# A change to a kernel

A Trainium2 kernel in raw Bass. Each change is traced through the code before it is run; then its result is given, and at the end why.

## The inputs

The reference program's inputs, by name, type and shape:

~~~text
x: float32 [8, 1024, 128]
adj: int32 [8, 1024, 1024]
L0_gnn_W: float32 [128, 128]
L0_gnn_a: float32 [256, 1]
L0_ffn_gamma: float32 [128]
L0_ffn_beta: float32 [128]
L0_ffn_Wr: float32 [128, 8]
L0_ffn_br: float32 [8]
L0_ffn_W1: float32 [8, 128, 256]
L0_ffn_b1: float32 [8, 256]
L0_ffn_W2: float32 [8, 256, 128]
L0_ffn_b2: float32 [8, 128]
L1_gnn_a0: float32 [128]
L1_gnn_a1: float32 [128]
L1_gnn_a2: float32 [128]
L1_gnn_a3: float32 [128]
L1_ffn_Wr: float32 [128, 8]
L1_ffn_br: float32 [8]
L1_ffn_W1: float32 [8, 128, 128]
L1_ffn_b1: float32 [8, 128]
L1_ffn_g1: float32 [8, 128]
L1_ffn_be1: float32 [8, 128]
L1_ffn_m1: float32 [8, 128]
L1_ffn_v1: float32 [8, 128]
L1_ffn_W2: float32 [8, 128, 128]
L1_ffn_b2: float32 [8, 128]
L1_ffn_g2: float32 [8, 128]
L1_ffn_be2: float32 [8, 128]
L1_ffn_m2: float32 [8, 128]
L1_ffn_v2: float32 [8, 128]
L1_ffn_Wo: float32 [8, 128, 128]
L1_ffn_bo: float32 [8, 128]
~~~

## The kernel

This version passes the check below. Parts that the changes do not touch are left out, as marked.

~~~python
from contextlib import ExitStack
from itertools import accumulate
import concourse.bass as bass
from concourse import mybir
F32 = mybir.dt.float32
BF16 = mybir.dt.bfloat16
I32 = mybir.dt.int32
ALU = mybir.AluOpType
ACT = mybir.ActivationFunctionType
AX_X = mybir.AxisListType.X
P = 128
# ... lines 12 to 18 stand in the diff
    def __init__(self):
        self.base, self.n = 0, 0
    def next(self):
        self.n += 1
        return self.base + self.n
    def now(self):
        return self.base + self.n
    def loop(self, turn, per):
        self.start, self.per = self.base + self.n, per
        self.base, self.n = self.start + turn * per, 0
    def end(self, turns):
        assert self.n == self.per, (self.n, self.per)
        self.base, self.n = self.start + turns * self.per, 0
def wait(eng, sem, value):
    if not isinstance(value, int) or value > 0:
        eng.wait_ge(sem, value)
def reached(n, k):
    return not isinstance(n, int) or n >= k
def program(nc, x, adj, p, out):
    B, N, D = x.shape
    NT = N // P
    E = p["L0_ffn_W1"].shape[0]
    HID = p["L0_ffn_W1"].shape[2]
    HC = HID // P
    assert D == P and N == 2 * HALF and HID == 2 * P and E * HID == 2 * N and E * P == N and N == NT * P
    with ExitStack() as whole:
        sems = []
        def sem(name):
            sems.append(name)
            return whole.enter_context(nc.semaphore(name))
        def sb(name, shape, dt=F32, ctx=whole):
            return ctx.enter_context(nc.sbuf_tensor(name, shape, dt))
        X = sb("X", [P, B * N])
        ident = sb("ident", [P, P])
        identb = sb("identb", [P, P], BF16)
        blockI = sb("blockI", [P, P], BF16)
        ones = sb("ones", [P, P], BF16)
        pick = sb("pick", [P, E * P], BF16)
        minus_half = sb("minus_half", [P, B * NT])
        eps_all = sb("eps_all", [P, B * NT])
        half8, eps8 = minus_half[:, 0:NT], eps_all[:, 0:NT]
        order = sb("order", [P, E])
        WIDE = P + 2 + E
        Wg = sb("Wg", [P, WIDE])
        gb = sb("gb", [P, 2])
        W1 = sb("W1", [P, E * HID])
        W2 = sb("W2", [P, E * HC * P])
        Wr0 = sb("Wr0", [P, E])
        br0 = sb("br0", [P, E])
        b20 = sb("b20", [P, E * P])
        V1 = sb("V1", [P, E * P])
        V2 = sb("V2", [P, E * P])
        Vo = sb("Vo", [P, E * P])
        Wr1 = sb("Wr1", [P, E])
        br1 = sb("br1", [P, E])
        bo1 = sb("bo1", [E, P])
        names = ([("L0_ffn_b1", E * HC), ("L0_ffn_gamma", 1), ("L0_ffn_beta", 1)]
# ... lines 76 to 186 left out
        WHOLE, PART = HALF, HALF // 2
        EARLY = 12
        WHOLES = -(-(2 * B * N - E * (WHOLE - 1)) // WHOLE)
        NR = 2 * B * N // PART + E - 1 - 2 * WHOLES
# ... lines 191 to 195 left out
        BLOCK = WHOLE
        SEATS = B * N + BLOCK
        SPARE = E * SEATS
        sorted_x = nc.dram_tensor("sorted_x", [E * SEATS + BLOCK, P], F32).ap()
        CLEARED = -(-(2 * WHOLES + NR) * PART // BLOCK)
        sorted_y = nc.dram_tensor("sorted_y", [CLEARED * BLOCK, P], F32).ap()
        def tiles_of(k):
            return (WHOLE if k < WHOLES else PART) // P
        assert P % E == 0 and P // E * BLOCK >= B * N
        zero = sb("zero", [P, BLOCK])
# ... lines 206 to 215 left out
        TAKEN, TO_READY, UNTIL_READY = 5, 10, 11
        with ExitStack() as ctx:
# ... lines 218 to 242 left out
            before = tile("before", [P, P], BF16)
# ... lines 244 to 271 left out
            (lg_ps, lg_read, dd_ready, share_ready, ch_ready, rk_ps, rk_read, at_ready, cstep, masks, table_step,
             tail_ready, tails, zero_ready, before_ready) = (sem("b_" + n) for n in (
                 "lg_ps", "lg_read", "dd_ready", "share_ready", "ch_ready", "rk_ps", "rk_read", "at_ready", "const_step",
                 "masks", "table_step", "tail_ready", "tails", "zero_ready",
# ... lines 276 to 283 left out
            sizes = {"XB": 3 * BLOCK, "XT": 2 * BLOCK, "W1E": 2 * HID, "W2E": 2 * HC * P, "B1E": 2 * HC, "ST": NT * 6,
# ... lines 285 to 288 left out
            XB = part("XB").rearrange("p (k t d) -> p k t d", k=3, t=4)
            XBP = part("XB").rearrange("p (k t d) -> p k t d", k=6, t=2)
            XT, W1E, W2E, B1E, RS0 = (part(n).rearrange("p (k n) -> p k n", k=2) for n in ("XT", "W1E", "W2E", "B1E", "RS"))
            ST0, MV0 = (part(n).rearrange("p (t n) -> p t n", t=NT) for n in ("ST", "MV"))
            assert ends["RS"] <= HELD and RING * BLOCK == HELD and HC * BLOCK == N
            YB = NMW[:, HELD:2 * HELD].rearrange("p (k t d) -> p k t d", k=RING, t=4)
            GE = R4[:, :, :].rearrange("p q (c n) -> p q c n", c=HC)
            bN, bU, bY = ([t[:, h * HALF:(h + 1) * HALF] for h in range(2)] for t in (T[0], T[1], O))
            XP = [m[:, :] for m in M]
            turned, xt_ready, w1_ready, w2_ready, u_ready, ge_ready, out_ready, yb_ready = (sem("bb_" + n) for n in (
                "turned", "xt_ready", "w1_ready", "w2_ready", "u_ready", "g_ready", "y_ready", "yb_ready"))
            xb_loaded = [sem(f"bb_xb_loaded{q}") for q in range(3)]
            part_loaded = adj_loaded[0:6]
            def rows_in(k):
                return XB[:, k % 3, :, :] if k < WHOLES else XBP[:, (k - WHOLES + 2) % 6, :, :]
            def rows_sem(k):
                return xb_loaded[k % 3] if k < WHOLES else part_loaded[(k - WHOLES) % 6]
            def rows_due(k):
                if k < WHOLES:
                    return 16 * (k // 3 + 1)
                return 16 * (B + (k - WHOLES) // 6 + 1)
            x0_step, x0_done = sem("bb_x0_step"), sem("bb_x0_done")
            X0_MEANS, X0_ROOT, X0_NORM, X0_TURNED, X0_READ = 1, 3, 5, 7, 9
            JOIN, NORM, TURN, LATE, ROWS_STEP = 24, 35, 37, 17, 2 * E + 1
            OTHERS, ROWS_FROM = RING + 1, RING + 1
            assert HC == 2 and NB == 46 and NT == 8 and ROWS_FROM + E < 18 and WHOLES == 25 and EARLY + 16 - 4 <= 24 <= JOIN and RING + E // 2 == EARLY == RING + 4
            assert JOIN + NT + 1 < NORM and TURN + 3 < NB
            block = ctx.enter_context(nc.Block(no_gpsimd_drain=True))
            THIRD = [(0, 3), (3, 6), (6, 8)]
            MH = [M[0], M[1], M[0]]
            def rows(b, t):
                return X[:, (b * NT + t) * P:(b * NT + t + 1) * P]
            def masks_due(eng, b, t):
                if t < BY_VECTOR:
                    eng.wait_ge(nm_ready, b * BY_VECTOR + t + 1)
                else:
                    eng.wait_ge(nma_ready, b * (NT - BY_VECTOR) + t - BY_VECTOR + 1)
            @block.sync
            def _(sp):
                def load(b):
                    for t in range(NT):
                        masks_due(sp, b - 1, t)
                        sp.dma_start(ADJ[:, t, :], adj[b, t * P:(t + 1) * P, :]).then_inc(adj_loaded[t], 16)
                def load_x(b):
                    sp.dma_start(X[:, b * N:(b + 1) * N].rearrange("p (t d) -> p t d", t=NT),
                                 x[b].rearrange("(t p) d -> p t d", p=P)).then_inc(x_loaded[b % 4], 16)
                def keep(b):
                    masks_due(sp, b, BY_VECTOR - 1)
                    masks_due(sp, b, NT - 1)
                    if b >= 1:
                        sp.wait_ge(kept, 16 * b)
                    sp.dma_start(kept_masks[b, :, :], NM[:, b % 2, :, :].rearrange("p t n -> p (t n)")).then_inc(kept, 16)
                load_x(1)
                load_x(2)
                load(1)
                load_x(3)
                keep(0)
                v = zero[:, :].rearrange("p (t d) -> p t d", d=P)
                sp.wait_ge(zero_ready, 1)
                def clear(blocks):
                    for k in blocks:
                        sp.dma_start(sorted_y[k * BLOCK:(k + 1) * BLOCK, :].rearrange("(p t) d -> p t d", p=P), v
                                     ).then_inc(tails, 16)
                for b in range(2, B):
                    load(b)
                    if b + 2 < B:
                        load_x(b + 2)
                    keep(b - 1)
                    if b == 3:
                        for dst, src in loads:
                            sp.dma_start(dst, src).then_inc(par_loaded, 16)
                    clear(range((b - 2) * CLEARED // (B - 2), (b - 1) * CLEARED // (B - 2)))
                keep(LAST)
                sp.wait_ge(kept, 16 * B)
                for b in range(1, LAST - 1):
                    for h in range(2):
                        sp.wait_ge(x_added[h], b + 1)
                    sp.dma_start(kept_x[b, :, :], X[:, b * N:(b + 1) * N]).then_inc(kept, 16)
                sp.dma_start(sorted_x[SPARE:SPARE + BLOCK, :].rearrange("(p t) d -> p t d", p=P), v).then_inc(tails, 16)
                sp.wait_ge(tails, 16 * (1 + CLEARED))
                sp.sem_inc(tail_rows, SENT_ALL - 16 * E)
                def tail_row(e):
                    sp.wait_ge(tail_ready, 1)
                    row = sp.value_load(tail[0:1, e:e + 1], min_val=e * SEATS, max_val=e * SEATS + B * N)
                    sp.dma_start(sorted_x[bass.ds(row, BLOCK), :].rearrange("(p t) d -> p t d", p=P), v).then_inc(tail_rows, 16)
                part_rows_at = {}
                def row_at(name, table, k, most):
                    if k < WHOLES:
                        return sp.value_load(table[0:1, k:k + 1], min_val=0, max_val=most)
                    if (k - WHOLES) % 3 == 0:
                        _, three = nc.values_load_multi_w_load_instructions(table[0:1, k:k + 3], engines=[mybir.EngineType.SP],
                                                                            min_val=0, max_val=most)
                        for i in range(3):
                            part_rows_at[name, k + i] = three[i]
                    return part_rows_at.pop((name, k))
                def load_block(k):
                    if k >= WHOLES + 6:
                        sp.wait_ge(turned, k - 5)
                    elif k >= WHOLES:
                        sp.wait_ge(turned, WHOLES - 2 + (k - WHOLES) // 2)
                    elif k >= 3:
                        sp.wait_ge(turned, k - 2)
                    row = row_at("from", FROM, k, SPARE)
                    if k == 0:
                        for q in range(2):
                            sp.wait_ge(sent[q], SENT_LOW)
                    if k == WHOLES:
                        for q in range(2):
                            sp.wait_ge(sent[q], SENT_ALL)
                        sp.wait_ge(tail_rows, SENT_ALL)
                    elif EARLY <= k < WHOLES:
                        need = sp.value_load(NEED[0:1, k:k + 1], min_val=SENT_LOW, max_val=SENT_ALL)
                        for q in range(2):
                            sp.wait_ge(sent[q], need)
                        sp.wait_ge(tail_rows, need)
                    sp.dma_start(rows_in(k), sorted_x[bass.ds(row, tiles_of(k) * P), :].rearrange("(p t) d -> p t d", p=P)
                                 ).then_inc(rows_sem(k), 16)
                def store(k):
                    row = row_at("to", TO, k, (CLEARED - 1) * BLOCK)
                    sp.wait_ge(yb_ready, k + 1)
                    if k >= 2:
                        sp.wait_ge(yb_stored[k % 2], 16 * (k // 2))
                    sp.dma_start(sorted_y[bass.ds(row, tiles_of(k) * P), :].rearrange("(p t) d -> p t d", p=P),
                                 YB[:, k % RING, 0:tiles_of(k), :]).then_inc(yb_stored[k % 2], 16)
                def late(n):
                    w, e = n // 4, n % 4 * 2
                    if n == 0:
                        for q in range(2):
                            sp.wait_ge(sent[q], SENT_ALL)
                    if w < 3:
                        dst, src = late_loads[w]
                        sp.dma_start(dst[:, e:e + 2, :], src[:, e:e + 2, :]).then_inc(late_loaded, 16)
                    elif w == 3:
                        sp.dma_start(mask0[:, e * HALF:(e + 2) * HALF], kept_masks[0, :, e * HALF:(e + 2) * HALF]
                                     ).then_inc(late_loaded, 16)
                sp.wait_ge(t_ready, LAST * NT)
                sp.wait_ge(table_step, TAKEN)
                for k in range(NB):
                    load_block(k)
                    if RING <= k < RING + E // 2:
                        tail_row(k - RING)
                    if k == RING:
                        sp.wait_ge(table_step, TO_READY)
# ... lines 432 to 446 left out
            def _(pool):
# ... lines 448 to 551 left out
                def gather(b, t):
                    for k in range(2):
                        col = b * 2 * NT + k * NT + t
                        g_.indirect_dma_start((y0, y1)[b][:, k * NT + t, :], None, sorted_y,
# ... lines 556 to 564 left out
                pool.wait_ge(table_step, UNTIL_READY)
# ... lines 566 to 570 left out
                    pool.wait_ge(turned, 18 + t // 2)
                    gather(0, t)
                pool.wait_ge(x0_done, X0_MEANS)
                g_.tensor_tensor(RS0[:, 0, :], MV0[:, :, 1], eps8, ALU.add).then_inc(x0_done, 1)
                pool.wait_ge(x0_done, X0_MEANS + 1)
                g_.tensor_tensor(RS0[:, 1, :], RS0[:, 0, :], half8, ALU.pow).then_inc(x0_done, 1)
                for q in range(2):
                    stored = pool.value_load(UNTIL[0:1, 2 + q:3 + q], min_val=16 * EARLY // 2, max_val=16 * ((NB + 1 - q) // 2))
                    hold(pool, yb_stored[q], stored)
                pool.wait_ge(early, 16 * 2 * NT)
                for t in range(NT):
                    if 40 + t <= NB:
                        pool.wait_ge(turned, 40 + t)
                    if t < NT - 2:
                        gather(1, t)
            @block.tensor
            def _(pe):
                def turn_x(b, h):
                    pe.wait_ge(x_loaded[b % 4], 16 * (b // 4 + 1))
                    if h == 0:
                        if b >= 1:
                            pe.wait_ge(h_ready[2], b)
                        if b >= 3 and not late_rank(b - 1):
                            pe.wait_ge(rk_read, b - 2)
                    elif b >= 1:
                        pe.wait_ge(f1r_ready, b)
                        if b == PCOL + 2:
                            pe.wait_ge(pcol_step, 2)
                    for t in range(4 * h, 4 * h + 4):
                        i = pe.transpose(M[h][:, t % 4 * P:(t % 4 + 1) * P], rows(b, t), ident[:, :])
                    i.then_inc(xnt_ps[h], 1)
                def project(b, k):
                    pe.wait_ge(xnt_ready[k > 0], b + 1)
                    if k == 0:
                        pe.wait_ge(xnt_ready[1], b + 1)
                    elif k == 2:
                        pe.wait_ge(h_ready[0], b + 1)
                    first, end = THIRD[k]
                    for t in range(first, end):
                        i = pe.matmul(MH[k][:, (t - first) * WIDE:(t - first + 1) * WIDE], XNT[:, t * P:(t + 1) * P], Wg[:, :],
                                      start=True, stop=True)
                    i.then_inc(h_ps[k], 1)
                def turn_f1(b):
                    pe.wait_ge(f2_ready, b + 1)
                    if b >= 2:
                        pe.wait_ge(x_added[1], b - 1)
                    pe.transpose(F1T[0:3 * NT, 0:P], F3[:, :, :].rearrange("p j t -> p (j t)"), identb[:, :]).then_inc(f1t_ps, 1)
                def turn_el(b, h):
                    pe.wait_ge(el_ready, 2 * b + h + 1)
                    if h == 0 and b + 2 < B:
                        pe.wait_ge(h_ready[2], b + 3)
                    elif h == 0:
                        pe.wait_ge(rk_read, b)
                    elif b + 2 < B:
                        pe.wait_ge(h_ready[1], b + 3)
                        if late_rank(b + 1):
# ... lines 627 to 632 stand in the diff
                def route(b, tiles):
                    pe.wait_ge(x_added[0], b + 1)
                    for t in tiles:
                        i = pe.matmul(M[0][:, t * E:(t + 1) * E], EL[:, t * P:(t + 1) * P], Wg[:, P + 2:WIDE], start=True, stop=True)
                    if tiles[-1] == NT - 1:
                        i.then_inc(lg_ps, 1)
                def rank(b):
                    pe.wait_ge(before_ready, 1)
                    pe.wait_ge(ch_ready, b + 1)
                    if late_rank(b + 2):
                        pe.wait_ge(h_ready[1], b + 4)
                    RK = ranks_of(b)
                    pe.matmul(RK[:, 0:(NT + 1) * E], before[:, :], CH[:, :, :], start=True, stop=False)
                    for t in range(NT):
                        later = NT - t
                        i = pe.matmul(RK[:, (t + 1) * E:(NT + 1) * E].rearrange("p (l e) -> p l e", e=E), ones[:, :],
                                      CH[:, t:t + 1, :].to_broadcast([P, later, E]), start=False, stop=(t == NT - 1))
                    i.then_inc(rk_ps, 1)
                def logits(g):
                    b, c = g // NT, g % NT
                    if c == 0:
                        pe.wait_ge(f1r_ready, b + 1)
                    if g >= 2:
                        pe.wait_ge(y_ready, g - 1)
                    t = T[g % 2]
                    for h in range(2):
                        for r in range(4 * h, 4 * h + 4):
                            if c == 0:
                                masks_due(pe, b, r)
                            pe.matmul(t[:, r * P:(r + 1) * P], NM[:, b % 2, r, c * P:(c + 1) * P],
                                      minusb[:, :], start=(r % 4 == 0), stop=False)
                            i = pe.matmul(t[:, r * P:(r + 1) * P], pick[:, r * P:(r + 1) * P], F1R[:, b % 2, :],
                                          start=False, stop=(r % 4 == 3))
                    i.then_inc(t_ready, 1)
                def attend(g, halves=(0, 1)):
                    b, c = g // NT, g % NT
                    pe.wait_ge(hs_ready, g + 1)
                    for h in halves:
                        if c == 0:
                            if b >= 1:
                                pe.wait_ge(el_ready, 2 * b - 1 + h)
                            pe.matmul(O[:, h * HALF:(h + 1) * HALF], ones[:, :], one_row[:, :], start=True, stop=False)
                        pe.matmul(O[:, h * HALF:(h + 1) * HALF], HS[:, g % 3, :], Y[:, g % 4, h * HALF:(h + 1) * HALF],
                                  start=False, stop=(c == NT - 1)).then_inc(pv_done, 1)
                pe.wait_ge(g_ready, 2)
                pe.matmul(T[0][:, 0:WIDE], EL[:, 0:P], Wg[:, :], start=True, stop=True)
                pe.matmul(T[0][:, WIDE:WIDE + E], EL[:, P:2 * P], Wr0[:, :], start=True, stop=True).then_inc(g_ps, 1)
                for h in range(2):
                    turn_x(0, h)
                pe.wait_ge(g_ready, 3)
                for k in range(3):
                    project(0, k)
                turn_f1(0)
                for g in range(G):
                    b, c = g // NT, g % NT
                    logits(g)
                    if c == 1 and b < LAST:
# ... lines 690 to 713 left out
                    if b == LAST and c == 1:
                        pe.wait_ge(table_step, 1)
                        pe.matmul(M[1][:, 0:1], before[:, :], ubf[:, 0:1], start=True, stop=True).then_inc(table_step, 1)
                    if b == LAST and c == 2:
                        pe.wait_ge(table_step, 3)
                        pe.matmul(M[0][0:1, 0:EARLY], rel[:, :], hot[:, 0:EARLY], start=True, stop=True)
                        pe.matmul(M[0][0:1, EARLY:2 * EARLY], ef[:, :], hot[:, 0:EARLY], start=True, stop=True
                                  ).then_inc(table_step, 1)
# ... lines 722 to 755 left out
                def turn_x0(h):
                    pe.wait_ge(x0_done, X0_NORM)
                    pe.wait_ge(table_step, TO_READY)
# ... lines 759 to 761 left out
                def rank_blocks():
                    pe.wait_ge(table_step, TAKEN + 1)
                    pe.matmul(TB[:, E:E + 2], before[:, :], ubf[:, :], start=True, stop=True)
                    pe.matmul(TB[:, 0:E], ones[:, :], below[:, :], start=True, stop=True).then_inc(table_step, 1)
                def list_blocks():
                    pe.wait_ge(table_step, TAKEN + 3)
# ... lines 768 to 775 left out
                    pe.matmul(TC[0:1, 5 * NB + 2:5 * NB + 4], both[:, :], within[:, :], start=True, stop=True
                              ).then_inc(table_step, 1)
# ... lines 778 to 802 left out
            def _(act):
# ... lines 804 to 815 left out
                                   ).then_inc(h_ready[k], 1)
                def relu(g):
                    b, c = g // NT, g % NT
                    act.wait_ge(t_ready, g + 1)
                    if c == 0:
                        act.wait_ge(f2_ready, b + 1)
                    if g >= 2:
                        act.wait_ge(y_ready, g - 1)
                    nc.scalar.activation(R4[:, g % 2, :], T[g % 2][:, :], ACT.Relu, bias=F2[:, b % 2, c:c + 1],
                                         scale=4.0).then_inc(r4_ready, 1)
                def prob(g):
                    act.wait_ge(y_ready, g + 1)
                    if g >= 4:
                        act.wait_ge(hs_ready, g - 3)
                    nc.scalar.activation(Y[:, g % 4, :], Y[:, g % 4, :], ACT.Exp, bias=NMX[:, g % 4:g % 4 + 1], scale=-1.0,
                                         accum_out=Z[:, g % 4:g % 4 + 1]).then_inc(pr_ready, 1)
                def convert(b, t):
                    act.wait_ge(adj_loaded[t], 16 * (b + 1))
                    if t == BY_VECTOR and b >= 2:
                        act.wait_ge(t_ready, (b - 1) * NT)
                        act.wait_ge(kept, 16 * (b - 1))
                    nc.scalar.activation(NM[:, b % 2, t, :], ADJ[:, t, :], ACT.Relu, bias=blocked[:, :], scale=BLOCKED
                                         ).then_inc(nma_ready, 1)
                def grown(b):
                    if b >= 1:
                        act.wait_ge(lg_ps, b)
                    for h in range(2):
                        act.wait_ge(pv_done, 2 * (b + 1) * NT - 1 + h)
                        nc.scalar.activation(EL[:, h * HALF:(h + 1) * HALF], O[:, h * HALF:(h + 1) * HALF], ACT.Exp,
                                             bias=minus1[:, :]).then_inc(ex_ready, 1)
                def weight(b):
                    act.wait_ge(dd_ready, 2 * b + 1)
                    if b >= 1:
                        act.wait_ge(share_ready, b)
                    nc.scalar.activation(ex[:, :], dd[:, :], ACT.Exp).then_inc(dd_ready, 1)
                expert = {}
                def first_weights(k):
                    if k == 0:
                        act.wait_ge(table_step, TAKEN)
                        act.wait_ge(kept, 16 * B)
                        act.wait_ge(par_loaded, 16 * len(loads))
                        act.wait_ge(pcol_step, 2)
                    if k >= 2:
                        act.wait_ge(ge_ready, 2 * k - 2)
                    expert[k] = act.value_load(EXPERT[0:1, k:k + 1], min_val=0, max_val=E - 1)
                    nc.scalar.copy(B1E[:, k % 2, :], pcol[:, bass.ds(expert[k] * HC + at["L0_ffn_b1"], HC)])
                    nc.scalar.copy(W1E[:, k % 2, :], W1[:, bass.ds(expert[k] * HID, HID)]).then_inc(w1_ready, 1)
                def second_weights(k):
                    if k >= 2:
                        act.wait_ge(out_ready, k - 1)
                    nc.scalar.copy(W2E[:, k % 2, :], W2[:, bass.ds(expert[k] * HC * P, HC * P)]).then_inc(w2_ready, 1)
                for h in range(2):
                    copy_xnt(0, h)
                for k in range(3):
                    copy_h(0, k)
                for t in range(BY_VECTOR, NT):
# ... lines 872 to 879 stand in the diff
                    if c == 0 and b >= 2:
                        weight(b - 2)
                    if c == 1 and b < LAST:
                        for h in range(2):
                            copy_xnt(b + 1, h)
# ... lines 885 to 894 stand in the diff
                    if b == LAST and c == 6:
                        second_weights(0)
                def tail_row(e):
                    act.wait_ge(tail_ready, 1)
                    row = act.value_load(tail[0:1, e:e + 1], min_val=e * SEATS, max_val=e * SEATS + B * N)
                    nc.scalar.dma_start(sorted_x[bass.ds(row, BLOCK), :].rearrange("(p t) d -> p t d", p=P),
                                        zero[:, :].rearrange("p (t d) -> p t d", d=P)).then_inc(tail_rows, 16)
                def keep_x(b):
                    for h in range(2):
                        act.wait_ge(x_added[h], b + 1)
                    nc.scalar.dma_start(kept_x[b, :, :], X[:, b * N:(b + 1) * N]).then_inc(kept, 16)
                def copy_bx(k):
                    act.wait_ge(turned, k + 1)
                    n = tiles_of(k) * P
                    nc.scalar.activation(XT[:, k % 2, 0:n], bN[k % 2][:, 0:n], ACT.Identity,
                                         bias=pcol[:, at["L0_ffn_beta"]:at["L0_ffn_beta"] + 1],
                                         scale=pcol[:, at["L0_ffn_gamma"]:at["L0_ffn_gamma"] + 1]).then_inc(xt_ready, 1)
                def gelu(k, c):
                    act.wait_ge(u_ready, 2 * k + c + 1)
                    if c == 0 and k >= 2:
                        act.wait_ge(out_ready, k - 1)
                    n = tiles_of(k) * P
                    nc.scalar.activation(GE[:, k % 2, c, 0:n], bU[c][:, 0:n], ACT.Gelu, bias=B1E[:, k % 2, c:c + 1]).then_inc(ge_ready, 1)
                def copy_x0(h):
                    act.wait_ge(x0_done, X0_TURNED)
                    nc.scalar.copy(x0t[:, h * HALF:(h + 1) * HALF], XP[h][:, :]).then_inc(x0_done, 1)
                prob(G - 1)
                copy_bx(0)
                grown(LAST)
                weight(LAST - 1)
                act.wait_ge(zero_ready, 1)
                for k in range(NB):
                    for c in range(HC):
                        gelu(k, c)
                    if k + 1 < NB:
                        copy_bx(k + 1)
                    if k + 2 < OTHERS:
                        first_weights(k + 2)
                    if k + 1 < OTHERS:
                        second_weights(k + 1)
                    if RING - 1 <= k < RING - 1 + E // 2:
                        tail_row(E // 2 + k - (RING - 1))
                    if k == TURN + 2:
                        for h in range(2):
                            copy_x0(h)
                    if k in (RING + E, RING + E + 2):
                        keep_x(LAST - 1 + (k - RING - E) // 2)
                    if k == JOIN + NT + 1:
                        act.wait_ge(x0_done, X0_MEANS)
                        keep_x(0)
                weight(LAST)
            @block.vector
            def _(dve):
                step = Count()
                v = nc.vector
                def op(f, *a, **k):
# ... lines 951 to 1019 left out
                def elu(b):
                    for h in range(2):
                        dve.wait_ge(ex_ready, 2 * b + h + 1)
                        el = EL[:, h * HALF:(h + 1) * HALF]
                        v.scalar_tensor_tensor(out=el, in0=el, scalar=1.0, in1=O[:, h * HALF:(h + 1) * HALF], op0=ALU.min,
                                               op1=ALU.max).then_inc(el_ready, 1)
# ... lines 1026 to 1073 left out
                def block_rows():
# ... lines 1075 to 1081 left out
                    op(v.tensor_scalar, jrow[:, :], jrow[:, :], float(BLOCK // E), None, ALU.mult)
# ... lines 1083 to 1089 left out
                def full_blocks():
                    op(v.tensor_tensor, pick8[:, :], mine[:, :], NEXT[:, :], ALU.mult)
                    op(v.tensor_reduce, got[:, :], pick8[:, :], AX_X, ALU.add)
                    op(v.tensor_scalar, got[:, :], got[:, :], -float(BLOCK), None, ALU.add)
                    op(v.tensor_tensor, full[:, :], got[:, :], rowno[:, :], ALU.is_ge)
                    v.tensor_copy(ubf[:, 0:1], full[:, :]).then_inc(table_step, 1)
                def take_full():
                    dve.wait_ge(table_step, 2)
                    op(v.tensor_copy, got[:, :], M[1][:, 0:1])
                    v.tensor_scalar(hot[:, 0:EARLY], kth[:, 0:EARLY], got[:, :], full[:, :], ALU.is_equal, ALU.mult
                                    ).then_inc(table_step, 1)
                def list_full():
                    dve.wait_ge(table_step, TAKEN - 1)
                    v.tensor_reduce(taken[:, :], hot[:, 0:EARLY], AX_X, ALU.add)
                    v.tensor_scalar(FROM[:, 0:EARLY], M[0][0:1, 0:EARLY], float(SPARE), None, ALU.add)
                    v.tensor_copy(EXPERT[:, 0:EARLY], M[0][0:1, EARLY:2 * EARLY]).then_inc(table_step, 1)
                TB, TC = M[0][:, 0:2 + E], M[1][:, 0:5 * NB + 4]
                def used_blocks():
# ... lines 1108 to 1120 left out
                    v.tensor_scalar(below[:, :], upto[:, :], used[:, :], None, ALU.mult).then_inc(table_step, 1)
                def take_rest():
                    dve.wait_ge(table_step, TAKEN + 2)
# ... lines 1124 to 1138 left out
                    v.tensor_tensor(hot[:, WHOLES:NB], hot[:, WHOLES:NB], hot2[:, :], ALU.add).then_inc(table_step, 1)
                    op(v.tensor_scalar, pick8[:, :], TB[:, 0:E], float(PART), -float(SPARE), ALU.mult, ALU.add)
                    v.scalar_tensor_tensor(out=shift8[:, :], in0=order[:, :], scalar=float(SEATS), in1=pick8[:, :],
                                           op0=ALU.mult, op1=ALU.add)
                def list_rest():
                    dve.wait_ge(table_step, TAKEN + 4)
                    op(v.scalar_tensor_tensor, out=kspare[:, :], in0=TC[0:1, 4 * NB:5 * NB], scalar=1.0, in1=koff[:, :],
                       op0=ALU.add, op1=ALU.mult)
                    v.tensor_scalar(FROM[:, EARLY:NB], TC[0:1, EARLY:NB], float(SPARE), None, ALU.add)
                    v.tensor_scalar(NEED[:, EARLY:NB], TC[0:1, 3 * NB + EARLY:4 * NB], -float(SENT_ALL - SENT_LOW),
                                    float(SENT_ALL), ALU.mult, ALU.add)
                    v.tensor_copy(EXPERT[:, EARLY:NB], TC[0:1, NB + EARLY:2 * NB])
                    v.tensor_tensor(TO[:, :], TC[0:1, 2 * NB:3 * NB], kspare[:, :], ALU.add).then_inc(table_step, 1)
                    op(v.tensor_copy, least[:, :], TC[0:1, 5 * NB:5 * NB + 4])
                    op(v.tensor_tensor, upto_k[:, :], least[:, 2:4], least[:, 0:2], ALU.subtract)
                    op(v.tensor_scalar, upto_k[:, :], upto_k[:, :], float(WHOLES - EARLY), None, ALU.add)
                    op(v.tensor_scalar, least[:, 2:4], least[:, 2:4], 1.0, None, ALU.min)
                    op(v.tensor_tensor, upto_k[:, :], upto_k[:, :], least[:, 2:4], ALU.mult)
                    op(v.tensor_tensor, upto_k[:, :], upto_k[:, :], least[:, 0:2], ALU.add)
                    op(v.tensor_scalar, upto_k[:, :], upto_k[:, :], float(EARLY), None, ALU.add)
                def list_stores():
                    for b in range(2):
                        op(v.tensor_scalar, stored_by[:, b, 0:NB], kth[0:1, :], upto_k[:, b:b + 1], 16.0, ALU.is_lt, ALU.mult)
                    op(v.tensor_reduce, until[:, :, :], stored_by[:, :, :].rearrange("p b (k q) -> p b q k", q=2), AX_X, ALU.add)
                    v.tensor_copy(UNTIL[:, :], until[:, :, :].rearrange("p b q -> p (b q)")).then_inc(table_step, 1)
                def col(n):
                    return pcol[:, at[f"L1_ffn_{n}"]:at[f"L1_ffn_{n}"] + E]
                def variances():
                    dve.wait_ge(pcol_step, 1)
                    v.tensor_copy(pcol[:, :], M[1][:, 0:R]).then_inc(pcol_step, 1)
                    dve.wait_ge(pcol_step, 2)
                    for k in range(2):
                        v.tensor_scalar(var[:, k * E:(k + 1) * E], col(f"v{k + 1}"), BN_EPS, None, ALU.add).then_inc(var_ready, 1)
                def batch_norms():
                    dve.wait_ge(half_ready, 2)
                    for k in range(2):
                        u, w = diff[:, k * E:(k + 1) * E], prod[:, k * E:(k + 1) * E]
                        s, t = bn[:, 2 * k * E:(2 * k + 1) * E], bn[:, (2 * k + 1) * E:(2 * k + 2) * E]
                        op(v.tensor_tensor, u, col(f"b{k + 1}"), col(f"m{k + 1}"), ALU.subtract)
                        op(v.tensor_tensor, s, col(f"g{k + 1}"), var[:, k * E:(k + 1) * E], ALU.mult)
                        op(v.tensor_tensor, w, u, s, ALU.mult)
                        v.tensor_tensor(t, w, col(f"be{k + 1}"), ALU.add)
                dve.wait_ge(g_ready, 1)
                v.tensor_scalar(EL[:, P:2 * P], EL[:, 0:P], gb[:, 1:2], float(P), ALU.mult, ALU.mult).then_inc(g_ready, 1)
                dve.wait_ge(g_ps, 1)
                v.tensor_tensor(Wg[:, :], Wg[:, :], T[0][:, 0:WIDE], ALU.subtract)
                v.tensor_tensor(br0[:, :], br0[:, :], T[0][:, WIDE:WIDE + E], ALU.add).then_inc(g_ready, 1)
                dve.wait_ge(x_loaded[0], 16)
                stats(0)
                op(v.memset, F1R[:, :, :], 0.0)
                v.memset(one_row[:, :], 1.0 / P)
                for e in range(E):
                    v.memset(NEXT[:, e:e + 1], float(e * SEATS))
                v.memset(CH[:, :, :], 0.0)
                v.memset(stored_by[:, :, :], 0.0)
                for t in range(BY_VECTOR):
                    convert(0, t)
                parts(0)
# ... lines 1197 to 1207 stand in the diff
                            full_blocks()
                    if c == 0 and b == 0:
                        dve.wait_ge(x_loaded[1], 16)
                        stats(1)
                    if c == STATS and b + 2 < B:
                        dve.wait_ge(x_loaded[(b + 2) % 4], 16 * ((b + 2) // 4 + 1))
                        stats(b + 2)
                    if b == LAST and c == 1:
                        take_full()
                    if b == LAST and c == 2:
# ... lines 1218 to 1224 stand in the diff
                    if c == 5 and b >= 1:
                        stats_r(b - 1)
# ... lines 1227 to 1233 stand in the diff
                    if c == 7 and 1 <= b < LAST:
                        choose_second(b - 1)
                    if c == 7 and b == PCOL:
                        variances()
                    if c == 7 and b == PCOL + 1:
                        batch_norms()
                share(G - 1)
                choose_second(LAST - 1)
                seat(LAST - 1)
                elu(LAST)
                add(LAST)
                stats_r(LAST)
                shares(LAST - 1)
                x0_at = Count()
                x0_joined_at, x0_stats_at = {}, {}
                def expert(k):
                    return dve.value_load(EXPERT[0:1, k:k + 1], min_val=0, max_val=E - 1)
                def first_weights(k, e):
                    dve.wait_ge(ge_ready, 2 * k - 2)
                    if k == OTHERS:
                        dve.wait_ge(w1_ready, OTHERS)
                    v.tensor_copy(B1E[:, k % 2, :], pcol[:, bass.ds(e * HC + at["L0_ffn_b1"], HC)])
                    v.tensor_copy(W1E[:, k % 2, :], W1[:, bass.ds(e * HID, HID)]).then_inc(w1_ready, 1)
                def second_weights(k, e):
                    if k == OTHERS:
                        dve.wait_ge(w2_ready, OTHERS)
                    v.tensor_copy(W2E[:, k % 2, :], W2[:, bass.ds(e * HC * P, HC * P)]).then_inc(w2_ready, 1)
                def finish(k, e):
                    dve.wait_ge(out_ready, k + 1)
                    if k == 0:
                        dve.wait_ge(kept, 16 * B)
                        dve.wait_ge(par_loaded, 16 * len(loads))
                    if k >= RING:
                        dve.wait_ge(yb_stored[k % 2], 16 * ((k - RING) // 2 + 1))
                    tiles = tiles_of(k)
                    v.tensor_tensor(YB[:, k % RING, 0:tiles, :], bY[k % 2][:, 0:tiles * P].rearrange("p (t d) -> p t d", d=P),
                                    b20[:, bass.ds(e * P, P)].unsqueeze(1).to_broadcast([P, tiles, P]), ALU.add
                                    ).then_inc(yb_ready, 1)
                def result_rows(e):
                    v.tensor_scalar(TMP[:, :], CHOSEN[:, :], float(E - e), shift8[:, e:e + 1], ALU.is_equal, ALU.mult
                                    ).then_inc(x0_step, 1)
                    dve.wait_ge(x0_step, x0_at.next())
                    v.tensor_tensor(ROW[:, :], ROW[:, :], TMP[:, :], ALU.add).then_inc(x0_step, 1)
                    dve.wait_ge(x0_step, x0_at.next())
                    if e == E - 1:
                        v.tensor_copy(ROW_I[:, :], ROW[:, :]).then_inc(x0_step, 1)
                        assert x0_at.next() == ROWS_STEP
                def rows0(t):
                    return X[:, t * P:(t + 1) * P]
                def join(t):
                    for k in range(2):
                        if k == 1:
                            dve.wait_ge(x0_step, x0_joined_at[t])
                        v.scalar_tensor_tensor(out=rows0(t), in0=y0[:, k * NT + t, :], scalar=SHARE[:, k * NT + t:k * NT + t + 1],
                                               in1=rows0(t), op0=ALU.mult, op1=ALU.add).then_inc(x0_step, 1)
                        x0_joined_at[t] = x0_at.next()
# ... lines 1290 to 1307 left out
                dve.wait_ge(table_step, TAKEN)
                e, coming, last = expert(0), None, None
                for k in range(NB):
# ... lines 1311 to 1336 left out
                    if k == EARLY - 2:
                        dve.wait_ge(table_step, TO_READY)
# ... lines 1339 to 1362 left out
        def edge_attention(kinds, ctx, pre):
# ... lines 1364 to 1406 left out
            def _(pool):
# ... lines 1408 to 1418 left out
                def gather(b):
# ... lines 1420 to 1423 left out
                    for t in range(2 * NT):
                        nc.gpsimd.indirect_dma_start(YG[:, t, :], None, sorted_y,
# ... lines 1426 to 1683 left out
        def one_kind(ctx):
# ... lines 1685 to 1759 left out
            def _(pool):
                step = Count()
                def gather(b, tiles):
                    for t in tiles:
# ... lines 1764 to 1767 left out
                        for k in range(2):
                            at_ = b * 2 * NT + k * NT + t
                            nc.gpsimd.indirect_dma_start(YG[b % 2][:, k * NT + t, :], None, sorted_y,
                                                         bass.IndirectOffsetOnAxis(ap=ROW_I[:, at_:at_ + 1], axis=0)
                                                         ).then_inc(gathered[t // 2], 16)
                def gather1(t):
                    for k in range(2):
                        at_ = 2 * NT + k * NT + t
                        nc.gpsimd.indirect_dma_start(y1[:, k * NT + t, :], None, sorted_y,
# ... lines 1777 to 2416 left out
~~~

## The check

Each version is built for the chip and then run in the instruction-level simulator with its race detector on. The run must end, and the outputs must be finite and agree with the reference within bounds. A version can fail by a data race, a semaphore race, a deadlock, NaN or inf, wrong values, a read of memory that it has not written, or a refusal by the build. The simulator fills memory that was never written with NaN and refuses most reads of bytes that still belong to an earlier tile.

## Change 1, to the kernel above

~~~diff
--- before.py
+++ after.py
@@ -12,7 +12,7 @@
 HALF = 512
 SLOPE = 0.2
 BLOCKED = -float(2 ** 55)
-BY_VECTOR = 4
+BY_VECTOR = 3
 EPS = 1e-5
 BN_EPS = 1e-3
 class Count:
@@ -627,6 +627,8 @@
                             pe.wait_ge(rk_read, b)
                     elif b == LAST:
                         pe.wait_ge(x_added[1], b)
+                    if b == LAST - 1 and h == 0:
+                        pe.wait_ge(table_step, TAKEN)
                     for t in range(4 * h, 4 * h + 4):
                         i = pe.transpose(M[h][:, t % 4 * P:(t % 4 + 1) * P], EL[:, t * P:(t + 1) * P], ident[:, :])
                     i.then_inc(elt_ps[h], 1)
@@ -872,8 +874,6 @@
                     convert(0, t)
                 for g in range(G):
                     b, c = g // NT, g % NT
-                    if c == 3 and b >= 1:
-                        grown(b - 1)
                     relu(g)
                     if g >= 1:
                         prob(g - 1)
@@ -885,10 +885,12 @@
                     if c == 2 and b < LAST:
                         for k in range(2):
                             copy_h(b + 1, k)
+                    if c == 2 and b >= 1:
+                        grown(b - 1)
                     if c == 3 and b < LAST:
                         copy_h(b + 1, 2)
                     if b < LAST:
-                        for t in (((), (), (), (), (4,), (5,), (6,), (7,)) if b == 0 else ((4,), (), (), (), (5,), (6,), (7,), ()))[c]:
+                        for t in (((), (), (), (3,), (4,), (5,), (6, 7), ()) if b == 0 else ((3, 4), (), (), (), (5,), (6,), (7,), ()))[c]:
                             convert(b + 1, t)
                     if b == LAST and c in (4, 5):
                         first_weights(c - 4)
@@ -1197,11 +1199,11 @@
                 copy_f1(0)
                 for g in range(G):
                     b, c = g // NT, g % NT
-                    if c == 3 and b >= 1:
-                        elu(b - 1)
                     shift(g)
                     if g >= 1:
                         share(g - 1)
+                    if c == 2 and b >= 1:
+                        elu(b - 1)
                     if c == (3 if late_rank(b) else 0) and b >= 2:
                         seat(b - 2)
                         if b == LAST:
@@ -1218,7 +1220,7 @@
                         list_full()
                     if c == 3 and b == 0:
                         block_rows()
-                    if c == 2 and b >= 2:
+                    if c == 3 and b >= 2:
                         shares(b - 2)
                     if c == 4 and b >= 1:
                         add(b - 1)
@@ -1227,7 +1229,7 @@
                     if c == 6 and b < LAST:
                         copy_f1(b + 1)
                     if b < LAST:
-                        for t in (((), (), (), (0, 1), (2, 3), (), (), ()) if b == 0 else ((0, 1), (), (2, 3), (), (), (), (), ()))[c]:
+                        for t in (((), (), (), (0, 1), (2,), (), (), ()) if b == 0 else ((0, 1), (), (2,), (), (), (), (), ()))[c]:
                             convert(b + 1, t)
                     if c == 6 and b >= 1:
                         choose_first(b - 1)
~~~

### Trace

1. Hunks in order.
- `BY_VECTOR` 4 to 3: moves mask tile 3 (`NM[:, b % 2, 3, :]`) from vector to scalar, and changes the `nm_ready`/`nma_ready` counts in `masks_due`.
- `turn_el`: new `pe.wait_ge(table_step, TAKEN)` for b = LAST-1, h = 0, ahead of the transposes into `M[0]`.
- Scalar: `grown(b-1)` moves from the head of c = 3 to c = 2 after `copy_h` (`O`, `EL`, `ex_ready`).
- Scalar convert tables: tile 3 added, slots changed.
- Vector: `elu(b-1)` moves from the head of c = 3 to c = 2 after `share(g-1)` (`EL`, `O`, `el_ready`).
- Vector: `shares(b-2)` moves from c = 2 to c = 3 (`share_ready`).
- Vector convert tables: tile 3 removed.

2. Mask counts. Does each batch produce what `masks_due` expects?
- Vector: b = 0 gives (0,1) at c = 3 and (2) at c = 4; b >= 1 gives (0,1) and (2). That is 3 a batch, in order.
- Scalar: b = 0 gives 3, 4, 5, (6,7) at c = 3 to 6; b >= 1 gives (3,4), 5, 6, 7. That is 5 a batch, in order, and NT-BY_VECTOR = 5. The opening `range(BY_VECTOR, NT)` gives 5 for batch 0.
- For batch 1, tile 3 needs `nma_ready` 1*5+0+1 = 6, the sixth scalar conversion. Tile 2 needs `nm_ready` 3+2+1 = 6. Batch 2, tile 7 needs 10+4+1 = 15. These agree, and `keep` uses `BY_VECTOR - 1` and `NT - 1`, so it follows.

3. Is the overwrite of the two-slot NM still guarded? Scalar `convert` waits when `t == BY_VECTOR and b >= 2`, now t = 3, still the first scalar tile. For convert(2,3), run in batch 1 at c = 0, it waits `t_ready` >= 8 (logits 0..7 issued and finished, the last readers of slot 0) and `kept` >= 16 (keep(0)). Tiles 4..7 follow on the same queue. For the last batch: `t_ready` (LAST-1)*8 and `kept` 16*(LAST-1). The guard moved with the constant. The vector convert body is left out, but its first tile is still 0.

4. Can the earlier converts stall the loads? convert(b+1,3) at c = 0 waits `adj_loaded[3]` 16*(b+2). `load(b+1)` on sync needs only batch b's masks, all converted during batch b-1, and earlier sync work is keep(b-1), which needs masks b-1. Nothing from batch b's later trips is needed. At b = 0, c = 3, `load(1)` needs the batch 0 masks made before the loop. No cycle.

5. Scalar order around `grown`. Old: relu(8b+2), prob(8b+1), copy_h(b+1,0), copy_h(b+1,1), no conversions at c = 2, then grown(b-1), relu(8b+3). New: the same, because both convert tables hold `()` at c = 2 and `second_weights` or `first_weights` belong to c >= 4. The scalar stream is identical here; only tile placement changes.

6. Vector `elu` at c = 2: does it wait on something that needs vector work behind it? It needs `ex_ready` 2(b-1)+h+1 from grown(b-1), which needs `pv_done` 16b-1+h, that is attend(8b-1), whose `hs_ready` comes from share(8b-1), already done. relu(8b+2) and prob(8b+1) ahead of grown need shift(8b) and shift(8b+1), done. copy_h needs project(b+1), whose turn_x waits `f1r_ready` and, when not late, `rk_read` from seat(b-2) at c = 0. Even if the tensor engine first runs logits(8b+3), it needs `y_ready` 8b+2, given by shift(8b+1). The work now behind elu (`list_full`, convert tile 2) feeds later trips. Part of the tensor loop is left out; the printed calls show no cycle.

7. What did the later `elu` protect? `el_ready` now rises before the vector's c = 2 tail. Its waiters are attend(8b), which restarts `O`, and turn_el(b-1), which writes `M[0]`, `M[1]`. elu increments per half after its read of that `O` half, and scalar reads of that half precede `ex_ready`. So `O` is safe.

8. `M[0]` in the last batch. list_full reads `M[0][0:1, 0:EARLY]` and `M[0][0:1, EARLY:2 * EARLY]`. Formerly elu(LAST-1) followed list_full, so `el_ready` implied those reads. Now it does not. Could the transpose overwrite them, or collide in the bank? The added line waits `table_step` >= 5. Count: full_blocks 1, tensor 2, take_full 3, tensor 4, list_full's last `tensor_copy` of EXPERT 5. Is the FROM read also finished at 5? It precedes that copy on the strict FIFO vector queue, and both are the same engine's reads, so the end of the later one follows it; the Trainium skill's VectorE page describes the pipeline emptying between ops.

9. Could that new wait deadlock? list_full waits 4 from the tensor matmuls at c = 2. If turn_el(LAST-1) preceded those matmuls, the former version would have hung too, since its elu came behind list_full. So turn_el stands after them, and list_full needs nothing later than step 4 and elu. elu itself waits on attend(8*LAST-1); its old position, before turn_el could run, needed the same. The wait closes without a cycle. Its increments are one serial chain, so 5 has one meaning; step 6 comes later from `used_blocks`.

10. `M[1]`. take_full reads `M[1][:, 0:1]` at c = 1, ahead of elu on vector, and turn_el h = 1 follows h = 0 on the tensor queue, already past step 5. No gap.

11. Other readers of `M` around turn_el(b-1) in middle batches. Scalar copies: h = 0 waits `h_ready[2]` b+2, h = 1 waits `h_ready[1]` b+2. Rank reads by seat(b-2): when late, seat is at c = 3, which followed elu before as well, and `rk_read` is waited explicitly; when not late, seat is at c = 0, before elu. For turn_el(LAST-1), `rk_read` LAST-1 is waited. full_blocks must be at c = 0 of LAST for take_full at c = 1, so it is unaffected.

12. `shares(b-2)` at c = 3. Its input weight(b-2) runs on scalar at c = 0 of batch b. The next weight(b-1), at c = 0 of batch b+1, waits `share_ready` b-1, reached by shares(b-2). The next writer of dd, choose_second(b-1), is at c = 7 or after the loop, after c = 3 on vector. With a late rank, shares now follows seat(b-2) instead of preceding it; with an early rank it already followed it, so that order was exercised. Last trip: shares(LAST-2) at LAST, c = 3, then shares(LAST-1) after the loop; counts stay in order. The body is left out, so its scratch cannot be traced.

13. Vector neighbours of elu: share(g-1) in front, list_full and a late seat behind. elu's inputs come from scalar and tensor through `ex_ready`, and add(b-1) at c = 4 remains behind it. No unsynchronised same-engine read appears in the printed lines.

14. Weighing. Counts, slot guards and deadlock paths close. The riskiest access is turn_el(LAST-1)'s write of `M[0]` against list_full's reads, closed by `pe.wait_ge(table_step, TAKEN)`. The residue is the unprinted bodies of shares and the vector convert. The forecast is a pass.

Verdict before the run: it passes the check (chance of passing: 84 in 100).

### Result

The version passed the check. It also gave the right result on a Trainium2 chip.

## Why change 1 passed

A near version failed with a data race:

~~~text
PsumBankConflict: PSUM bank conflict (core 0): PE WRITE(M0) and the earlier DVE READ(M0) both use PSUM bank 6, partitions 0-31, and nothing orders them: the earlier instruction is DVE instruction #749 and engine PE is only synchronized with DVE instructions through #746.
Prior Instruction I-8368 : DVE TensorCopy out=[dt.int32@EXPERT_set:[[46, 1], [1, 12]]] in=[dt.float32@M0_set+12:[[512, 1], [1, 12]]]  update:S[b_table_step]++1
[cut]
~~~

From that version to this one:

~~~diff
--- before.py
+++ after.py
@@ -346,4 +346,8 @@
                 v = zero[:, :].rearrange("p (t d) -> p t d", d=P)
                 sp.wait_ge(zero_ready, 1)
+                def clear(blocks):
+                    for k in blocks:
+                        sp.dma_start(sorted_y[k * BLOCK:(k + 1) * BLOCK, :].rearrange("(p t) d -> p t d", p=P), v
+                                     ).then_inc(tails, 16)
                 for b in range(2, B):
                     load(b)
@@ -354,4 +358,5 @@
                         for dst, src in loads:
                             sp.dma_start(dst, src).then_inc(par_loaded, 16)
+                    clear(range((b - 2) * CLEARED // (B - 2), (b - 1) * CLEARED // (B - 2)))
                 keep(LAST)
                 sp.wait_ge(kept, 16 * B)
@@ -361,5 +366,5 @@
                     sp.dma_start(kept_x[b, :, :], X[:, b * N:(b + 1) * N]).then_inc(kept, 16)
                 sp.dma_start(sorted_x[SPARE:SPARE + BLOCK, :].rearrange("(p t) d -> p t d", p=P), v).then_inc(tails, 16)
-                sp.wait_ge(tails, 16)
+                sp.wait_ge(tails, 16 * (1 + CLEARED))
                 sp.sem_inc(tail_rows, SENT_ALL - 16 * E)
                 def tail_row(e):
@@ -623,4 +628,6 @@
                     elif b == LAST:
                         pe.wait_ge(x_added[1], b)
+                    if b == LAST - 1 and h == 0:
+                        pe.wait_ge(table_step, TAKEN)
                     for t in range(4 * h, 4 * h + 4):
                         i = pe.transpose(M[h][:, t % 4 * P:(t % 4 + 1) * P], EL[:, t * P:(t + 1) * P], ident[:, :])
~~~

The weakest place was the early `elu(b - 1)`. In the last batch it now runs ahead of `list_full`, so `el_ready` no longer implies that the vector reads of `M[0][0:1, 0:EARLY]` and `M[0][0:1, EARLY:2 * EARLY]` are over. The transposes of `turn_el(LAST - 1, 0)` write that tensor. Before the change, `elu` stood behind `list_full`, and its `el_ready` increment gave the order.

The added `pe.wait_ge(table_step, TAKEN)` restores it. The steps are `full_blocks` 1, matmul 2, `take_full` 3, matmuls 4 and the EXPERT `tensor_copy` 5, and `TAKEN` is 5.

The near version lacks that wait. Its message names the copy: DVE #749, output EXPERT with 12 elements, input M0+12, `table_step` +1. The write is only named as PE on M0, likely this transpose. PE knew DVE only through #746, likely an `elu` instruction. The `clear` and `tails` lines do not touch M0.

The rule comes from the message (bank 6, partitions 0-31, unordered) and agrees with the Trainium skill's PSUM page, where accesses by two engines to one bank and quadrant at the same time collide, whatever addresses in it they touch. The near version on a chip: not run.

The new wait closes no cycle: `list_full` needs step 4, from matmuls that must precede `turn_el`, since otherwise the passing kernel would have hung.

The trace in hindsight. The forecast was right. Step 8 decided it: the message confirms that the EXPERT copy is the unordered read and that it raises `table_step`, while the count to 5 comes from the printed code. Step 4 leaves out that `load(2)` also sits behind `sp.wait_ge(zero_ready, 1)`, whose increment is not printed. Step 8 leans on the emptying pipeline, though the same page says that an op which is not held starts earlier. Step 9 infers the unprinted place of `turn_el` by a sound argument. Steps 3 and 12 rest partly on left-out bodies of the vector convert and `shares`. The pass settles those doubts and step 6's for this build and its inputs in the simulator; the chip gave the right result in the run reported.

To carry over. When an instruction whose semaphore another engine waits on moves ahead of its neighbours, list the reads that used to stand before it and that the semaphore covered without naming them. Check each PSUM read among them for a wait of its own before the next engine's write to that bank and quadrant.
